# A change to a kernel

A Trainium2 kernel in raw Bass. Each change is traced through the code before it is run; then its result is given, and at the end why.

## The inputs

From the reference program:

~~~python
kernel_name = 'mk_cond_resid_d2_seqx_r8_08b205'
~~~

The reference program's inputs, by name, type and shape:

~~~text
x: float32 [128, 32, 256]
cond_2048: float32 [128, 256]
L0_cond_W_emb: float32 [256, 512]
L0_cond_b_emb: float32 [512]
L0_cond_g_norm: float32 [256]
L0_cond_W_qkv: float32 [256, 768]
L0_cond_g_q: float32 [16]
L0_cond_g_k: float32 [16]
L0_cond_W_out: float32 [256, 256]
L1_cond_W_ih: float32 [256, 768]
L1_cond_W_hh: float32 [256, 768]
L1_cond_b_ih: float32 [768]
L1_cond_b_hh: float32 [768]
~~~

## The kernel

This version passes the check below. Parts that the changes do not touch are left out, as marked.

~~~python
from contextlib import ExitStack
import concourse.bass as bass
from concourse import mybir
F32 = mybir.dt.float32
F32R = mybir.dt.float32r
ALU = mybir.AluOpType
ACT = mybir.ActivationFunctionType
AX_X = mybir.AxisListType.X
P = 128
B, T, D = 128, 32, 256
HEADS, DH = 16, 16
KC = D // P
GB = P // T
NG = B // GB
HC = HEADS // KC
# ... lines 16 to 24 stand in the diff
    ctx = ExitStack()
    with ctx:
        def sb(name, shape, dt=F32):
            return ctx.enter_context(nc.sbuf_tensor(name, shape, dt))
        def bank(name):
            return ctx.enter_context(nc.psum_tensor(name, [P, BANK], F32))
        def sem(name):
            return ctx.enter_context(nc.semaphore(name))
        ident = sb("ident", [P, P])
# ... lines 34 to 37 left out
        wqkv_hi = sb("wqkv_hi", [P, KC, 3 * D], F32R)
        wqkv_lo = sb("wqkv_lo", [P, KC, 3 * D], F32R)
# ... lines 40 to 57 left out
        x_in = sb("x_in", [P, NG, D])
        square_x = sb("square_x", [P, D])
        xhat = sb("xhat", [P, 2, D])
        xmod = sb("xmod", [P, 2, D])
        xn = sb("xn", [P, 2, D])
        xn_hi = sb("xn_hi", [P, 2, D], F32R)
        xn_lo = sb("xn_lo", [P, 2, D], F32R)
# ... lines 65 to 71 stand in the diff
        newton_b = sb("newton_b", [P, 2, NS])
        rs = sb("rs", [P, 2, NS])
        qkn = sb("qkn", [P, 2, 2 * D])
        kT = sb("kT", [P, 2, D])
        qT = sb("qT", [P, 4, D])
        k_diag = sb("k_diag", [P, 2, KC * GB, HC, T])
        v_diag = sb("v_diag", [P, 4, GB, HEADS, VW])
        row_max = sb("row_max", [P, 2, HEADS])
        logits = sb("logits", [P, 2, HEADS * T])
        probs = sb("probs", [P, 2, HEADS * T])
        probsT = sb("probsT", [P, 2, HEADS, T])
        inv_sum = sb("inv_sum", [P, 2, HEADS])
        o_sb = sb("o_sb", [P, 2, D])
        oT = sb("oT", [P, 2, D])
        oT_hi = sb("oT_hi", [P, 2, D], F32R)
        oT_lo = sb("oT_lo", [P, 2, D], F32R)
        x2 = sb("x2", [P, 2, D])
        x2T = sb("x2T", [P, KC * T * B])
# ... lines 90 to 100 left out
            sizes = {k: v for k, v in zip("abc", shape)}
            return flat.rearrange(f"p ({names}) -> p {names}", **sizes)
        r_g, z_g, omz, rh, npre, n_g, zh, zn = (gru_tile(KC, B) for _ in range(8))
# ... lines 104 to 110 stand in the diff
        vec_loaded = sem("vec_loaded")
        qkv_loaded = sem("qkv_loaded")
        wo_loaded = sem("wo_loaded")
# ... lines 114 to 129 left out
        wo_hi_ready = sem("wo_hi_ready")
        wo_ready = sem("wo_ready")
        wih_hi_ready = sem("wih_hi_ready")
# ... lines 133 to 141 stand in the diff
        rs_ready = sem("rs_ready")
        xhat_ready = sem("xhat_ready")
        xT_ps = sem("xT_ps")
        xmod_ready = sem("xmod_ready")
        xn_ready = sem("xn_ready")
        xn_hi_ready = sem("xn_hi_ready")
        xn_lo_ready = sem("xn_lo_ready")
        qk_ps = sem("qk_ps")
        v_ps = sem("v_ps")
        sq_ready = sem("sq_ready")
        qkn_ready = sem("qkn_ready")
        v_ready = sem("v_ready")
        qkT_ps = sem("qkT_ps")
        kT_ready = sem("kT_ready")
        qT_ready = sem("qT_ready")
        k_diag_ready = [sem("k_diag_ready0"), sem("k_diag_ready1")]
        s_ps = sem("s_ps")
        max_ready = sem("max_ready")
        logits_ready = sem("logits_ready")
        probs_ready = sem("probs_ready")
        probsT_ready = sem("probsT_ready")
        o_ps = sem("o_ps")
        inv_ready = sem("inv_ready")
        o_ready = sem("o_ready")
        oT_ready = sem("oT_ready")
        oT_hi_ready = sem("oT_hi_ready")
        oT_lo_ready = sem("oT_lo_ready")
        w_ps = sem("w_ps")
        x2_ready = sem("x2_ready")
        x2T_ps = sem("x2T_ps")
        x2T_ready = sem("x2T_ready")
# ... lines 173 to 185 left out
        y_ps = sem("y_ps")
        y_ready = sem("y_ready")
        out_done = [sem("out_done0"), sem("out_done1")]
        def group(base, u, lag, count=NG):
            g = base + (u - lag)
            if isinstance(g, int) and not 0 <= g < count:
                return None
            return g
        def later(g, n):
            return not isinstance(g, int) or g >= n
        def spread(g, slot):
            return (g - slot) * (8 * HC) + 16 * HC
        def pipeline(eng, body, last):
            for i in range(FIRST_LOOPED):
                body(i - i % UNROLL, i % UNROLL)
            with eng.Fori(FIRST_LOOPED // UNROLL, NG // UNROLL) as q:
                for u in range(UNROLL):
                    body(q * UNROLL, u)
            for i in range(NG, last + 1):
# ... lines 205 to 211 stand in the diff
        def pair_index(base, n):
            return (base // 4) * 2 + n if isinstance(base, int) else turn[0] * 2 + n
        def has_pair(base, n):
            return not isinstance(base, int) or base // 2 + n < T // 2
        def x2T_pair(u):
            return x2T[:, :].rearrange("p (c u n) -> p c u n", c=KC, n=2 * B)[:, :, u, :]
        turn = [0]
        def gru_steps(eng, body):
# ... lines 220 to 227 left out
        R_COL, Z_COL, IN_COL, HN_COL, SPARE_COL = 0, 2 * B, 0, 2 * B, 3 * B
        block = ctx.enter_context(nc.Block())
        @block.sync
        def _(sp):
# ... lines 232 to 237 left out
            sp.dma_start(stage_w[:, :, :], w_qkv.rearrange("(c p) n -> p c n", p=P)).then_inc(qkv_loaded, 16)
            load_x(1)
            sp.dma_start(stage_wo[:, :, :], w_out.rearrange("(c p) n -> p c n", p=P)).then_inc(wo_loaded, 16)
            load_x(2)
            sp.dma_start(w_hh_sb[:, :, :], w_hh.rearrange("(c p) n -> p c n", p=P)).then_inc(hh_loaded, 16)
            for i in range(3, len(x_loaded)):
                load_x(i)
            sp.wait_ge(wqkv_ready, 1)
# ... lines 246 to 260 stand in the diff
                    sp.wait_ge(x2T_ready, NG)
                    sp.dma_start(out[:, :, :].rearrange("b (u e) d -> b u (e d)", e=2)[:, q * 2 + slot, :],
                                 y_out[:, slot, :, :].rearrange("p e d -> p (e d)")).then_inc(out_done[slot], 16)
            for slot in range(2):
                sp.wait_ge(out_done[slot], 16 * (T // 4))
        @block.gpsimd
        def _(pool):
            pool.memset(ident[:, :], 0.0).then_inc(ident_zero, 1)
# ... lines 269 to 274 stand in the diff
                pool.wait_ge(wih_hi_ready, 1)
                pool.tensor_tensor(wih_lo[:, :, :], stage_w[:, :, :], wih_hi[:, :, :].bitcast(F32),
                                   ALU.subtract).then_inc(wih_ready, 1)
            def body(base, u):
                g = group(base, u, LAG_MOD)
                if g is not None:
                    slot = (u - LAG_MOD) % 2
                    shift = mod_shift[:, :, g, :].unsqueeze(3).broadcast_to([P, KC, GB, T])
                    pool.wait_ge(xmod_ready, g + 1)
                    if later(g, 2):
                        pool.wait_ge(xn_lo_ready, g - 1)
# ... lines 286 to 310 stand in the diff
                pool.tensor_tensor(pair_lo[:, slot, :, :], x2T_pair(u), pair_hi[:, slot, :, :].bitcast(F32),
                                   ALU.subtract).then_inc(pair_lo_ready, 1)
            split_pair(0, 0)
            split_pair(1, 1)
            def step(base, s):
                t = base + s
                for c in range(KC):
# ... lines 318 to 325 stand in the diff
                    pool.wait_ge(y_ps, t - 1)
# ... lines 327 to 332 stand in the diff
            act.dma_start(w_emb_sb[:, :, :], w_emb.rearrange("(c p) n -> p c n", p=P)).then_inc(emb_loaded, 16)
            for row, vector in ((0, b_ih), (6, b_hh), (12, b_emb), (16, g_norm)):
                n = vector.shape[0] // P
                act.dma_start(vec_rows[row:row + n, :], vector.rearrange("(n p) -> n p", p=P)).then_inc(vec_loaded, 16)
            for row, gain in ((18, g_q), (19, g_k)):
                act.dma_start(vec_rows[row:row + 1, :].rearrange("o (h d) -> o h d", d=DH),
                              gain.unsqueeze(0).unsqueeze(0).broadcast_to([1, HC, DH])).then_inc(vec_loaded, 16)
            act.preload_act_table_set("natural_log_exp_and_others")
            act.wait_ge(vec_ps, 1)
            act.copy(vec_cols[:, :], p_o[:, 0:20]).then_inc(vec_cols_ready, 1)
            act.wait_ge(condT_ps, 1)
            act.copy(h[:, 1, :, :], p_w[:, 0:KC * B].rearrange("p (c b) -> p c b", c=KC)).then_inc(condT_ready, 1)
# ... lines 345 to 350 stand in the diff
                    if isinstance(n, int):
# ... lines 352 to 361 stand in the diff
                if g is not None:
                    slot = (u - LAG_PV) % 2
                    act.wait_ge(logits_ready, g + 1)
# ... lines 365 to 448 stand in the diff
            def split_pair(u, slot):
                act.copy(pair_hi[:, slot, :, :], x2T_pair(u)).then_inc(pair_hi_ready, 1)
            split_pair(0, 0)
            split_pair(1, 1)
            def step(base, s):
                t = base + s
                pair_slot, e = s // 2, s % 2
                for c in range(KC):
# ... lines 457 to 463 left out
                    act.activation(omz[:, c, :], z_in, ACT.Sigmoid, bias=bneg[:, KC + c:KC + c + 1],
                                   scale=-1.0).then_inc(omz_ready[c], 1)
# ... lines 466 to 485 stand in the diff
            dve.memset(v_diag[:, :, :, :, :], 0.0).then_inc(diag_clear, 1)
            dve.wait_ge(diag_clear, 1)
            for b in range(GB):
                last = dve.memset(v_diag[T * b:T * b + T, :, b, :, DH:VW], 1.0)
            last.then_inc(ones_ready, 1)
            dve.wait_ge(vec_cols_ready, 1)
            dve.scalar_tensor_tensor(out=gqk[:, :], in0=gq_col, scalar=DH ** -0.5, in1=gk_col,
                                     op0=ALU.mult, op1=ALU.mult).then_inc(vec_ready, 1)
            dve.tensor_scalar(bemb1[:, :], bemb[:, 0:KC], 1.0, None, ALU.add).then_inc(vec_ready, 1)
# ... lines 495 to 508 left out
            def output_weights():
                dve.wait_ge(wo_loaded, 16)
                dve.wait_ge(ident_ready, 1)
                for c in range(KC):
                    last = dve.tensor_tensor(stage_wo[:, c, c * P:c * P + P], stage_wo[:, c, c * P:c * P + P],
                                             ident[:, :], ALU.add)
                last.then_inc(wo_sum, 1)
# ... lines 516 to 518 left out
                dve.tensor_tensor(wo_lo[:, :, :], stage_wo[:, :, :], wo_hi[:, :, :].bitcast(F32),
                                  ALU.subtract).then_inc(wo_ready, 1)
            def gru_biases():
                dve.tensor_tensor(bsum[:, :], bih[:, 0:2 * KC], bhh[:, 0:2 * KC], ALU.add).then_inc(gru_bias, 1)
# ... lines 523 to 545 stand in the diff
                    dve.wait_ge(xT_ps, g + 1)
                    if later(g, 2):
                        dve.wait_ge(xn_ready, g - 1)
                    dve.tensor_tensor(xmod[:, slot, :].rearrange("p (c b t) -> p c b t", c=KC, b=GB),
# ... lines 550 to 620 stand in the diff
                for c in range(KC):
                    xnh = gru_bank(pair_slot, c, 1)
                    dve.wait_ge(r_ready[c], t + 1)
                    dve.scalar_tensor_tensor(out=rh[:, c, :], in0=xnh[:, HN_COL:HN_COL + B],
                                             scalar=bhh[:, 2 * KC + c:2 * KC + c + 1], in1=r_g[:, c, :],
                                             op0=ALU.add, op1=ALU.mult).then_inc(rh_ready[c], 1)
# ... lines 627 to 632 stand in the diff
                    dve.wait_ge(zh_ready[c], t + 1)
                    if later(t, 2):
# ... lines 635 to 640 stand in the diff
                terms = [(a[c], w[c]) for c in range(KC) for a, w in ((hi, whi), (hi, wlo), (lo, whi))]
                for i, (a, w) in enumerate(terms):
                    last = pe.matmul(dst, a, w, start=start and i == 0, stop=i == len(terms) - 1,
                                     skip_group_check=True)
                return last
            pe.wait_ge(ident_ready, 1)
            pe.wait_ge(vec_loaded, 16 * 6)
            pe.transpose(p_o[:, 0:20], vec_rows[:, :], ident[0:20, 0:20]).then_inc(vec_ps, 1)
            pe.wait_ge(cond_loaded, 16)
            for c in range(KC):
                last = pe.transpose(p_w[:, c * B:c * B + B], cond_sb[:, c * P:c * P + P], ident[:, :])
            last.then_inc(condT_ps, 1)
            pe.wait_ge(condT_ready, 1)
            pe.wait_ge(emb_loaded, 16)
            for m in range(2 * KC):
                for c in range(KC):
# ... lines 657 to 696 stand in the diff
                        .then_inc(w_ps, 1)
                g = group(base, u, LAG_PV)
                if g is not None:
                    pe.wait_ge(probsT_ready, g + 1)
                    pe.wait_ge(v_ready, g + 1)
                    if later(g, 1):
                        pe.wait_ge(o_ready, g)
                    for hq in range(HEADS // 4):
                        for j in range(4):
                            c, e = hq // 2, hq % 2
                            head = HC * c + 2 * j + e
                            dst = p_o[32 * j:32 * j + 32, 0:GB * HEADS // 4 * VW]\
                                .rearrange("p (b n f) -> p b n f", b=GB, f=VW)[:, :, hq, :]
# ... lines 710 to 748 stand in the diff
            def input_gates(slot, c, part):
                xhi = [pair_hi[:, slot, k, :] for k in range(KC)]
                xlo = [pair_lo[:, slot, k, :] for k in range(KC)]
                for name, col in ((("r", R_COL), ("z", Z_COL)), (("n", IN_COL),))[part]:
                    whi, wlo = gate(wih_hi, name, c), gate(wih_lo, name, c)
                    dst = gru_bank(slot, c, part)[:, col:col + 2 * B]
                    products(dst, whi, wlo, xhi, xlo, start=name != "z")
            def state_gates(s, c, k):
# ... lines 757 to 759 left out
                for name, dst in (("z", rz[:, Z_COL + e * B:Z_COL + e * B + B]), ("n", xnh[:, HN_COL:HN_COL + B]),
                                  ("r", rz[:, R_COL + e * B:R_COL + e * B + B])):
                    last = pe.matmul(dst, gate(w_hh_sb, name, c)[k], moving, start=name == "n" and k == 0,
# ... lines 763 to 820 left out
~~~

## The check

Each version is built for the chip and then run in the instruction-level simulator with its race detector on. The run must end, and the outputs must be finite and agree with the reference within bounds. A version can fail by a data race, a semaphore race, a deadlock, NaN or inf, wrong values, a read of memory that it has not written, or a refusal by the build. The simulator fills memory that was never written with NaN and refuses most reads of bytes that still belong to an earlier tile.

## Change 1, to the kernel above

~~~diff
--- before.py
+++ after.py
@@ -16,9 +16,16 @@
 BANK = 512
 VW = DH + 1
 RMS_EPS = 1e-6
-LAG_X, LAG_MOD, LAG_QKV, LAG_S, LAG_PV, LAG_OUT = 0, 1, 2, 4, 5, 6
+LAG_X = 0
+LAG_MOD = 1
+LAG_QK = 2
+LAG_V = LAG_QKT = 3
+LAG_S = 5
+LAG_PV = 6
+LAG_OUT = 7
+LAG_X2T = 8
 UNROLL = 4
-FIRST_LOOPED = 8
+FIRST_LOOPED = 12
 def adaptive_attention_gru(
     nc: bass.Bass, x, cond, w_emb, b_emb, g_norm, w_qkv, g_q, g_k, w_out, w_ih, w_hh, b_ih, b_hh, out,
 ):
@@ -65,7 +72,8 @@
         NS = 2 * HEADS + 1
         square_qk = sb("square_qk", [P, 2 * D])
         ss = sb("ss", [P, 2, NS])
-        ms = sb("ms", [P, 2, NS])
+        ms4 = sb("ms4", [P, 2, NS])
+        threes = sb("threes", [P, NS])
         ln_ms = sb("ln_ms", [P, 2, NS])
         rs0 = sb("rs0", [P, 2, NS])
         newton_a = sb("newton_a", [P, 2, NS])
@@ -104,7 +112,9 @@
         yT = gru_tile(2, KC, B)
         y_out = gru_tile(2, 2, D)
         banks = [bank(f"bank{i}") for i in range(8)]
-        p_xT, p_qk, p_v, p_qkT, p_s, p_o, p_w, p_x2T = banks
+        p_xT, p_vx2, p_qkT, p_s, p_o, p_w = banks[0:6]
+        p_qk = banks[6:8]
+        p_x2T, p_v = p_vx2[:, 0:D], p_vx2[:, D:2 * D]
         x_loaded = [sem(f"x_loaded{i}") for i in range(8)]
         cond_loaded = sem("cond_loaded")
         emb_loaded = sem("emb_loaded")
@@ -133,9 +143,10 @@
         wih_ready = sem("wih_ready")
         gru_bias = sem("gru_bias")
         gru_bias_ready = sem("gru_bias_ready")
+        threes_ready = sem("threes_ready")
         ssx_ready = sem("ssx_ready")
         ssqk_ready = sem("ssqk_ready")
-        ms_ready = sem("ms_ready")
+        ms4_ready = sem("ms4_ready")
         ln_ready = sem("ln_ready")
         rs0_ready = sem("rs0_ready")
         newton_step = sem("newton_step")
@@ -205,7 +216,7 @@
                 body(i - i % UNROLL, i % UNROLL)
         def norm_columns(n):
             if isinstance(n, int):
-                return (0 if n >= LAG_QKV else NS - 1), (NS if n < NG else NS - 1)
+                return (0 if n >= LAG_QK else NS - 1), (NS if n < NG else NS - 1)
             return 0, NS
         def gru_bank(pair_slot, chunk, part):
             return banks[4 * pair_slot + 2 * chunk + part]
@@ -246,15 +257,15 @@
             sp.dma_start(stage_w[:, :, :], w_ih.rearrange("(c p) n -> p c n", p=P)).then_inc(ih_loaded, 16)
             sp.wait_ge(ones_ready, 1)
             def body(base, u):
-                g = group(base, u, LAG_QKV)
-                if g is not None:
-                    slot = (u - LAG_QKV) % 2
+                g = group(base, u, LAG_QKT)
+                if g is not None:
+                    slot = (u - LAG_QKT) % 2
                     sp.wait_ge(kT_ready, g + 1)
                     for hd in range(HC):
                         rows = slice(DH * hd, DH * hd + DH)
                         sp.dma_start(k_diag[rows, slot, :, hd, :],
                                      kT[rows, slot, :].rearrange("p (j k) -> p j k", k=T)).then_inc(k_diag_ready[slot], 16)
-            pipeline(sp, body, NG - 1 + LAG_QKV)
+            pipeline(sp, body, NG - 1 + LAG_QKT)
             with sp.Fori(0, T // 4) as q:
                 for slot in range(2):
                     sp.wait_ge(y_ready, q * 4 + 2 * slot + 2)
@@ -269,6 +280,7 @@
             pool.wait_ge(ident_zero, 1)
             pool.affine_select(out=ident[:, :], in_=ident[:, :], compare_op=ALU.not_equal, fill=1.0, base=0,
                                pattern=[[-1, P]], channel_multiplier=1).then_inc(ident_ready, 1)
+            LATE_WEIGHTS = NG
             def split_late_weights():
                 pool.wait_ge(ih_loaded, 16)
                 pool.tensor_copy(wih_hi[:, :, :], stage_w[:, :, :]).then_inc(wih_hi_ready, 1)
@@ -286,25 +298,46 @@
                     pool.tensor_tensor(xn[:, slot, :].rearrange("p (c b t) -> p c b t", c=KC, b=GB),
                                        xmod[:, slot, :].rearrange("p (c b t) -> p c b t", c=KC, b=GB),
                                        shift, ALU.add).then_inc(xn_ready, 1)
-                    pool.wait_ge(xn_hi_ready, g + 1)
-                    if later(g, 2):
-                        pool.wait_ge(v_ps, g - 1)
-                    pool.tensor_tensor(xn_lo[:, slot, :], xn[:, slot, :], xn_hi[:, slot, :].bitcast(F32),
-                                       ALU.subtract).then_inc(xn_lo_ready, 1)
-                g = group(base, u, LAG_PV)
-                if g is not None:
-                    slot = (u - LAG_PV) % 2
-                    pool.wait_ge(oT_hi_ready, g + 1)
-                    if later(g, 2):
-                        pool.wait_ge(w_ps, g - 1)
+                o = group(base, u, LAG_OUT)
+                if o is not None:
+                    slot = (u - LAG_OUT) % 2
+                    pool.wait_ge(oT_hi_ready, o + 1)
+                    if later(o, 2):
+                        pool.wait_ge(w_ps, o - 1)
                     pool.tensor_tensor(oT_lo[:, slot, :].rearrange("p (c b t) -> p b c t", c=KC, b=GB),
                                        oT[:, slot, :].rearrange("p (b c t) -> p b c t", c=KC, b=GB),
                                        oT_hi[:, slot, :].bitcast(F32).rearrange("p (c b t) -> p b c t", c=KC, b=GB),
                                        ALU.subtract).then_inc(oT_lo_ready, 1)
-                if isinstance(base, int) and base + u == LAG_QKV:
+                if g is not None:
+                    slot = (u - LAG_MOD) % 2
+                    pool.wait_ge(xn_hi_ready, g + 1)
+                    if later(g, 2):
+                        pool.wait_ge(v_ps, g - 1)
+                    pool.tensor_tensor(xn_lo[:, slot, :], xn[:, slot, :], xn_hi[:, slot, :].bitcast(F32),
+                                       ALU.subtract).then_inc(xn_lo_ready, 1)
+                n = group(base, u, LAG_X, NG + LAG_QK)
+                if n is not None:
+                    nslot = u % 2
+                    lo, hi = norm_columns(n)
+                    y0, a, b = rs0[:, nslot, lo:hi], newton_a[:, nslot, lo:hi], newton_b[:, nslot, lo:hi]
+                    pool.wait_ge(rs0_ready, n + 1)
+                    pool.tensor_tensor(a, y0, y0, ALU.mult).then_inc(newton_step, 1)
+                    pool.wait_ge(newton_step, 3 * n + 1)
+                    pool.tensor_tensor(b, a, ms4[:, nslot, lo:hi], ALU.mult).then_inc(newton_step, 1)
+                    pool.wait_ge(newton_step, 3 * n + 2)
+                    pool.tensor_tensor(a, threes[:, lo:hi], b, ALU.subtract).then_inc(newton_step, 1)
+                    pool.wait_ge(newton_step, 3 * n + 3)
+                    if later(n, 2):
+                        pool.wait_ge(xhat_ready, min(n - 1, NG) if isinstance(n, int) else n - 1)
+                        if later(n, 2 + LAG_QK):
+                            pool.wait_ge(qkn_ready, n - 1 - LAG_QK)
+                    pool.tensor_tensor(rs[:, nslot, lo:hi], a, y0, ALU.mult).then_inc(rs_ready, 1)
+                if isinstance(base, int) and base + u == LATE_WEIGHTS:
                     split_late_weights()
+            pool.memset(threes[:, :], 3.0).then_inc(threes_ready, 1)
+            pool.wait_ge(threes_ready, 1)
             pool.wait_ge(mod_ready, 1)
-            pipeline(pool, body, NG - 1 + LAG_PV)
+            pipeline(pool, body, NG - 1 + LAG_OUT)
             pool.wait_ge(x2T_ready, NG)
             def split_pair(u, slot):
                 pool.wait_ge(pair_hi_ready, u + 1)
@@ -318,8 +351,6 @@
                     pool.wait_ge(z_ready[c], t + 1)
                     pool.tensor_tensor(zh[:, c, :], z_g[:, c, :], h[:, (s + 1) % 2, c, :],
                                        ALU.mult).then_inc(zh_ready[c], 1)
-                if s % 2 == 1 and has_pair(base, s // 2 + 2):
-                    split_pair(pair_index(base, s // 2 + 2), s // 2)
                 pool.wait_ge(h_ready[0], t + 1)
                 pool.wait_ge(h_ready[1], t + 1)
                 if later(t, 2):
@@ -327,6 +358,8 @@
                 pool.tensor_tensor(yT[:, s % 2, :, :], h[:, s % 2, :, :],
                                    x2T[:, :].rearrange("p (c t b) -> p c t b", c=KC, b=B)[:, :, t, :],
                                    ALU.add).then_inc(yT_ready, 1)
+                if s % 2 == 0 and has_pair(base, s // 2 + 2):
+                    split_pair(pair_index(base, s // 2 + 2), s // 2)
             gru_steps(pool, step)
         @block.scalar
         def _(act):
@@ -345,6 +378,11 @@
             act.wait_ge(qkv_loaded, 16)
             act.copy(wqkv_hi[:, :, :], stage_w[:, :, :]).then_inc(wqkv_hi_ready, 1)
             def body(base, u):
+                m = group(base, u, LAG_MOD)
+                if m is not None:
+                    act.wait_ge(rs_ready, m + 1)
+                    if later(m, 2):
+                        act.wait_ge(xT_ps, m - 1)
                 n = group(base, u, LAG_X)
                 nslot = u % 2
                 if n is not None:
@@ -352,10 +390,10 @@
                         if n % 4 == 0:
                             act.wait_ge(x_loaded[n // 4], 16)
                         if n == FIRST_LOOPED - 1:
-                            for loaded in x_loaded[2:]:
+                            for loaded in x_loaded[FIRST_LOOPED // 4:]:
                                 act.wait_ge(loaded, 16)
                     if later(n, 2):
-                        act.wait_ge(ms_ready, n - 1)
+                        act.wait_ge(ms4_ready, n - 1)
                     if later(n, 1):
                         act.wait_ge(ssx_ready, n)
                 g = group(base, u, LAG_PV)
@@ -365,84 +403,80 @@
                     if later(g, 2):
                         act.wait_ge(probsT_ready, g - 1)
                     act.activation(probs[:, slot, :], logits[:, slot, :], ACT.Exp).then_inc(probs_ready, 1)
+                if m is not None:
+                    mslot = (u - LAG_MOD) % 2
+                    act.activation(xhat[:, mslot, :], x_in[:, m, :], ACT.Copy,
+                                   scale=rs[:, mslot, NS - 1:NS]).then_inc(xhat_ready, 1)
                 if n is not None:
                     act.activation(square_x[:, :], x_in[:, n, :], ACT.Square, scale=(DH / D) ** 0.5,
                                    accum_out=ss[:, nslot, NS - 1:NS]).then_inc(ssx_ready, 1)
-                g = group(base, u, LAG_QKV)
+                g = group(base, u, LAG_QK)
                 if g is not None:
                     act.wait_ge(qk_ps, g + 1)
                     if later(g, 1):
                         act.wait_ge(ssqk_ready, g)
-                    act.activation(square_qk[:, :], p_qk[:, :], ACT.Square).then_inc(sq_ready, 1)
+                    act.activation(square_qk[:, :], p_qk[(u - LAG_QK) % 2][:, :], ACT.Square).then_inc(sq_ready, 1)
+                g = group(base, u, LAG_OUT)
+                if g is not None:
+                    slot = (u - LAG_OUT) % 2
+                    act.wait_ge(oT_ready, g + 1)
+                    if later(g, 2):
+                        act.wait_ge(w_ps, g - 1)
+                    act.copy(oT_hi[:, slot, :].rearrange("p (c b t) -> p b c t", c=KC, b=GB),
+                             oT[:, slot, :].rearrange("p (b c t) -> p b c t", c=KC, b=GB))\
+                       .then_inc(oT_hi_ready, 1)
                 def values(sequences):
                     for b in sequences:
                         rows = slice(T * b, T * b + T)
-                        last = act.copy(v_diag[rows, (u - LAG_QKV) % 4, b, :, 0:DH],
-                                        p_v[rows, 0:D].rearrange("p (h d) -> p h d", h=HEADS))
+                        last = act.copy(v_diag[rows, (u - LAG_V) % 4, b, :, 0:DH],
+                                        p_v[rows, :].rearrange("p (h d) -> p h d", h=HEADS))
                     return last
-                if g is not None:
-                    act.wait_ge(v_ps, g + 1)
-                    if later(g, 4):
-                        act.wait_ge(o_ps, g - 3)
-                    if isinstance(g, int) and g == 0:
+                v = group(base, u, LAG_V)
+                if v is not None:
+                    act.wait_ge(v_ps, v + 1)
+                    if later(v, 4):
+                        act.wait_ge(o_ps, v - 3)
+                    if isinstance(v, int) and v == 0:
                         act.wait_ge(ones_ready, 2)
+                d = group(base, u, LAG_X2T)
+                if d is not None:
+                    act.wait_ge(x2T_ps, d + 1)
+                if v is not None:
                     values(range(0, 2))
-                n = group(base, u, LAG_X, NG + LAG_QKV)
+                if d is not None:
+                    act.copy(x2T[:, :].rearrange("p (c t g b) -> p c t g b", c=KC, t=T, b=GB)[:, :, :, d, :],
+                             p_x2T.rearrange("p (c b t) -> p c t b", c=KC, b=GB)).then_inc(x2T_ready, 1)
+                if m is not None:
+                    slot = (u - LAG_MOD) % 2
+                    act.wait_ge(xn_ready, m + 1)
+                    if later(m, 2):
+                        act.wait_ge(v_ps, m - 1)
+                    act.copy(xn_hi[:, slot, :], xn[:, slot, :]).then_inc(xn_hi_ready, 1)
+                n = group(base, u, LAG_X, NG + LAG_QK)
                 if n is not None:
                     lo, hi = norm_columns(n)
-                    act.wait_ge(ms_ready, n + 1)
-                    act.activation(ln_ms[:, nslot, lo:hi], ms[:, nslot, lo:hi], ACT.Ln).then_inc(ln_ready, 1)
+                    act.wait_ge(ms4_ready, n + 1)
+                    act.activation(ln_ms[:, nslot, lo:hi], ms4[:, nslot, lo:hi], ACT.Ln).then_inc(ln_ready, 1)
                     act.wait_ge(ln_ready, n + 1)
                     if later(n, 2):
                         act.wait_ge(rs_ready, n - 1)
                     act.activation(rs0[:, nslot, lo:hi], ln_ms[:, nslot, lo:hi], ACT.Exp,
                                    scale=-0.5).then_inc(rs0_ready, 1)
-                if g is not None:
+                if v is not None:
                     values(range(2, GB)).then_inc(v_ready, 1)
-                n = group(base, u, LAG_X)
-                if n is not None:
-                    act.wait_ge(rs_ready, n + 1)
-                    if later(n, 2):
-                        act.wait_ge(xT_ps, n - 1)
-                g = group(base, u, LAG_MOD)
-                if g is not None:
-                    slot = (u - LAG_MOD) % 2
-                    if later(g, 2):
-                        act.wait_ge(v_ps, g - 1)
-                    act.wait_ge(xn_ready, g + 1)
-                    act.copy(xn_hi[:, slot, :], xn[:, slot, :]).then_inc(xn_hi_ready, 1)
-                if n is not None:
-                    act.activation(xhat[:, nslot, :], x_in[:, n, :], ACT.Copy,
-                                   scale=rs[:, nslot, NS - 1:NS]).then_inc(xhat_ready, 1)
-                g = group(base, u, LAG_QKV)
-                if g is not None:
-                    slot = (u - LAG_QKV) % 2
+                g = group(base, u, LAG_QKT)
+                if g is not None:
+                    slot = (u - LAG_QKT) % 2
                     act.wait_ge(qkT_ps, g + 1)
                     if later(g, 2):
                         act.wait_ge(k_diag_ready[slot], spread(g - 2, slot))
-                    act.copy(kT[:, (u - LAG_QKV) % 2, :], p_qkT[:, D:2 * D]).then_inc(kT_ready, 1)
+                    act.copy(kT[:, slot, :], p_qkT[:, D:2 * D]).then_inc(kT_ready, 1)
                     if later(g, 4):
                         act.wait_ge(s_ps, g - 3)
-                d = group(base, u, LAG_OUT)
-                if d is not None:
-                    act.wait_ge(x2T_ps, d + 1)
-                if g is not None:
-                    act.activation(qT[:, (u - LAG_QKV) % 4, :], p_qkT[:, 0:D], ACT.Copy,
+                    act.activation(qT[:, (u - LAG_QKT) % 4, :], p_qkT[:, 0:D], ACT.Copy,
                                    scale=gqk[:, 0:1]).then_inc(qT_ready, 1)
-                if d is not None:
-                    act.copy(x2T[:, :].rearrange("p (c t g b) -> p c t g b", c=KC, t=T, b=GB)[:, :, :, d, :],
-                             p_x2T[:, 0:D].rearrange("p (c b t) -> p c t b", c=KC, b=GB)).then_inc(x2T_ready, 1)
-                g = group(base, u, LAG_PV)
-                if g is not None:
-                    slot = (u - LAG_PV) % 2
-                    act.wait_ge(oT_ready, g + 1)
-                    if later(g, 2):
-                        act.wait_ge(w_ps, g - 1)
-                    act.copy(oT_hi[:, slot, :].rearrange("p (c b t) -> p b c t", c=KC, b=GB),
-                             oT[:, slot, :].rearrange("p (b c t) -> p b c t", c=KC, b=GB))\
-                       .then_inc(oT_hi_ready, 1)
             act.wait_ge(vec_ready, 1)
-            pipeline(act, body, NG - 1 + LAG_OUT)
+            pipeline(act, body, NG - 1 + LAG_X2T)
             act.preload_act_table(ACT.Sigmoid)
             act.wait_ge(gru_bias_ready, 1)
             act.wait_ge(x2T_ready, NG)
@@ -466,20 +500,9 @@
                     act.wait_ge(npre_ready[c], t + 1)
                     act.activation(n_g[:, c, :], npre[:, c, :], ACT.Tanh,
                                    bias=bih[:, 2 * KC + c:2 * KC + c + 1]).then_inc(n_ready[c], 1)
-                    if c == 0 and s % 2 == 1 and has_pair(base, s // 2 + 2):
-                        split_pair(pair_index(base, s // 2 + 2), s // 2)
-                if later(t, 1):
-                    store_step(t - 1, (s - 1) % 4, 1 - pair_slot)
-            def store_step(t, s, pair_slot):
-                act.wait_ge(y_ps, t + 1)
-                if s % 2 == 0 and later(t, 4):
-                    act.wait_ge(out_done[s // 2], (t - s) * 4)
-                for c in range(KC):
-                    last = act.copy(y_out[:, s // 2, s % 2, c * P:c * P + P],
-                                    gru_bank(pair_slot, c, 1)[:, SPARE_COL:SPARE_COL + P])
-                last.then_inc(y_ready, 1)
+                if e == 0 and has_pair(base, s // 2 + 2):
+                    split_pair(pair_index(base, s // 2 + 2), s // 2)
             gru_steps(act, step)
-            store_step(T - 1, 3, 0)
         @block.vector
         def _(dve):
             dve.memset(k_diag[:, :, :, :, :], 0.0).then_inc(ones_ready, 1)
@@ -523,23 +546,30 @@
                 dve.wait_ge(gru_bias, 1)
                 dve.tensor_scalar(bneg[:, :], bsum[:, :], -1.0, None, ALU.mult).then_inc(gru_bias_ready, 1)
             def body(base, u):
+                o = group(base, u, LAG_OUT)
+                if o is not None:
+                    slot = (u - LAG_OUT) % 2
+                    o_heads = p_o[:, 0:GB * HEADS // 4 * VW].rearrange("p (n f) -> p n f", f=VW)
+                    dve.wait_ge(o_ps, o + 1)
+                    dve.reciprocal(inv_sum[:, slot, :], o_heads[:, :, DH]).then_inc(inv_ready, 1)
+                    dve.wait_ge(inv_ready, o + 1)
+                    dve.tensor_tensor(o_sb[:, slot, :].rearrange("p (n d) -> p n d", d=DH), o_heads[:, :, 0:DH],
+                                      inv_sum[:, slot, :].unsqueeze(2).broadcast_to([P, HEADS, DH]),
+                                      ALU.mult).then_inc(o_ready, 1)
                 g = group(base, u, LAG_PV)
                 if g is not None:
                     slot = (u - LAG_PV) % 2
-                    s_heads = p_s[:, :].rearrange("p (h k) -> p h k", h=HEADS)
-                    dve.wait_ge(s_ps, g + 1)
-                    dve.tensor_reduce(row_max[:, slot, :], s_heads, AX_X, ALU.max).then_inc(max_ready, 1)
-                    dve.wait_ge(max_ready, g + 1)
-                    if later(g, 2):
-                        dve.wait_ge(probs_ready, g - 1)
-                    dve.tensor_tensor(logits[:, slot, :].rearrange("p (h k) -> p h k", h=HEADS), s_heads,
-                                      row_max[:, slot, :].unsqueeze(2).broadcast_to([P, HEADS, T]),
-                                      ALU.subtract).then_inc(logits_ready, 1)
                     dve.wait_ge(probs_ready, g + 1)
                     if later(g, 2):
                         dve.wait_ge(o_ps, g - 1)
                     dve.transpose(probsT[:, slot, :, :].rearrange("p h q -> p (h q)"), probs[:, slot, :])\
                        .then_inc(probsT_ready, 1)
+                if o is not None:
+                    slot = (u - LAG_OUT) % 2
+                    dve.wait_ge(o_ready, o + 1)
+                    if later(o, 2):
+                        dve.wait_ge(oT_lo_ready, o - 1)
+                    dve.transpose(oT[:, slot, :], o_sb[:, slot, :]).then_inc(oT_ready, 1)
                 g = group(base, u, LAG_MOD)
                 if g is not None:
                     slot = (u - LAG_MOD) % 2
@@ -550,71 +580,67 @@
                                       p_xT[:, 0:D].rearrange("p (c b t) -> p c b t", c=KC, b=GB),
                                       mod_scale[:, :, g, :].unsqueeze(3).broadcast_to([P, KC, GB, T]),
                                       ALU.mult).then_inc(xmod_ready, 1)
-                g = group(base, u, LAG_QKV)
+                g = group(base, u, LAG_QKT)
+                if g is not None:
+                    slot = (u - LAG_QKT) % 2
+                    dve.wait_ge(rs_ready, g + LAG_QK + 1)
+                    if later(g, 2):
+                        dve.wait_ge(qkT_ps, g - 1)
+                    dve.tensor_tensor(qkn[:, slot, :].rearrange("p (h d) -> p h d", d=DH),
+                                      p_qk[slot][:, :].rearrange("p (h d) -> p h d", d=DH),
+                                      rs[:, (u - 1) % 2, 0:2 * HEADS].unsqueeze(2).broadcast_to([P, 2 * HEADS, DH]),
+                                      ALU.mult).then_inc(qkn_ready, 1)
+                g = group(base, u, LAG_QK)
                 nslot = u % 2
                 if g is not None:
                     dve.wait_ge(sq_ready, g + 1)
                     dve.tensor_reduce(ss[:, nslot, 0:2 * HEADS],
                                       square_qk[:, :].rearrange("p (h d) -> p h d", d=DH),
                                       AX_X, ALU.add).then_inc(ssqk_ready, 1)
-                n = group(base, u, LAG_X, NG + LAG_QKV)
+                n = group(base, u, LAG_X, NG + LAG_QK)
                 if n is not None:
                     lo, hi = norm_columns(n)
                     if g is not None:
                         dve.wait_ge(ssqk_ready, g + 1)
                     if lo < NS - 1 < hi or g is None:
                         dve.wait_ge(ssx_ready, n + 1)
-                    dve.tensor_scalar(ms[:, nslot, lo:hi], ss[:, nslot, lo:hi], 1.0 / DH, RMS_EPS,
-                                      ALU.mult, ALU.add).then_inc(ms_ready, 1)
-                d = group(base, u, LAG_OUT)
-                if d is not None:
+                    if later(n, 2):
+                        dve.wait_ge(rs_ready, n - 1)
+                    dve.tensor_scalar(ms4[:, nslot, lo:hi], ss[:, nslot, lo:hi], 4.0 / DH, 4.0 * RMS_EPS,
+                                      ALU.mult, ALU.add).then_inc(ms4_ready, 1)
+                g = group(base, u, LAG_S)
+                s_heads = p_s[:, :].rearrange("p (h k) -> p h k", h=HEADS)
+                if g is not None:
+                    slot = (u - LAG_S) % 2
+                    dve.wait_ge(s_ps, g + 1)
+                    dve.tensor_reduce(row_max[:, slot, :], s_heads, AX_X, ALU.max).then_inc(max_ready, 1)
+                if o is not None:
                     slot = (u - LAG_OUT) % 2
-                    dve.wait_ge(w_ps, d + 1)
-                    if later(d, 2):
-                        dve.wait_ge(x2T_ps, d - 1)
-                    dve.tensor_tensor(x2[:, slot, :], p_w[:, 0:D], x_in[:, d, :], ALU.add).then_inc(x2_ready, 1)
-                if n is not None:
-                    y0, a, b = rs0[:, nslot, lo:hi], newton_a[:, nslot, lo:hi], newton_b[:, nslot, lo:hi]
-                    dve.wait_ge(rs0_ready, n + 1)
-                    dve.scalar_tensor_tensor(out=a, in0=y0, scalar=-0.5, in1=y0, op0=ALU.mult,
-                                             op1=ALU.mult).then_inc(newton_step, 1)
-                    dve.wait_ge(newton_step, 2 * n + 1)
-                    dve.tensor_tensor(b, a, ms[:, nslot, lo:hi], ALU.mult).then_inc(newton_step, 1)
-                    dve.wait_ge(newton_step, 2 * n + 2)
-                    if later(n, 2) and n_has_x(n - 2):
-                        dve.wait_ge(xhat_ready, n - 1)
-                    dve.scalar_tensor_tensor(out=rs[:, nslot, lo:hi], in0=b, scalar=1.5, in1=y0, op0=ALU.add,
-                                             op1=ALU.mult).then_inc(rs_ready, 1)
-                if g is not None:
-                    slot = (u - LAG_QKV) % 2
-                    dve.wait_ge(rs_ready, n + 1)
-                    if later(g, 2):
-                        dve.wait_ge(qkT_ps, g - 1)
-                    dve.tensor_tensor(qkn[:, slot, :].rearrange("p (h d) -> p h d", d=DH),
-                                      p_qk[:, :].rearrange("p (h d) -> p h d", d=DH),
-                                      rs[:, nslot, 0:2 * HEADS].unsqueeze(2).broadcast_to([P, 2 * HEADS, DH]),
-                                      ALU.mult).then_inc(qkn_ready, 1)
-                g = group(base, u, LAG_PV)
-                if g is not None:
-                    slot = (u - LAG_PV) % 2
-                    o_heads = p_o[:, 0:GB * HEADS // 4 * VW].rearrange("p (n f) -> p n f", f=VW)
-                    dve.wait_ge(o_ps, g + 1)
-                    dve.reciprocal(inv_sum[:, slot, :], o_heads[:, :, DH]).then_inc(inv_ready, 1)
-                    dve.wait_ge(inv_ready, g + 1)
-                    dve.tensor_tensor(o_sb[:, slot, :].rearrange("p (n d) -> p n d", d=DH), o_heads[:, :, 0:DH],
-                                      inv_sum[:, slot, :].unsqueeze(2).broadcast_to([P, HEADS, DH]),
-                                      ALU.mult).then_inc(o_ready, 1)
-                    dve.wait_ge(o_ready, g + 1)
-                    if later(g, 2):
-                        dve.wait_ge(oT_lo_ready, g - 1)
-                    dve.transpose(oT[:, slot, :], o_sb[:, slot, :]).then_inc(oT_ready, 1)
-                if isinstance(base, int) and base + u == LAG_QKV:
+                    dve.wait_ge(w_ps, o + 1)
+                    if later(o, 2):
+                        dve.wait_ge(x2T_ps, o - 1)
+                    dve.tensor_tensor(x2[:, slot, :], p_w[:, 0:D], x_in[:, o, :], ALU.add).then_inc(x2_ready, 1)
+                if g is not None:
+                    slot = (u - LAG_S) % 2
+                    dve.wait_ge(max_ready, g + 1)
+                    if later(g, 2):
+                        dve.wait_ge(probs_ready, g - 1)
+                    dve.tensor_tensor(logits[:, slot, :].rearrange("p (h k) -> p h k", h=HEADS), s_heads,
+                                      row_max[:, slot, :].unsqueeze(2).broadcast_to([P, HEADS, T]),
+                                      ALU.subtract).then_inc(logits_ready, 1)
+                if isinstance(base, int) and base + u == LAG_QK:
                     output_weights()
-                if isinstance(base, int) and base + u == LAG_QKV + 1:
+                if isinstance(base, int) and base + u == LAG_QK + 1:
                     gru_biases()
-            def n_has_x(n):
-                return not isinstance(n, int) or n < NG
             pipeline(dve, body, NG - 1 + LAG_OUT)
+            def store_step(t, s, pair_slot):
+                dve.wait_ge(y_ps, t + 1)
+                if s % 2 == 0 and later(t, 4):
+                    dve.wait_ge(out_done[s // 2], (t - s) * 4)
+                for c in range(KC):
+                    last = dve.tensor_copy(y_out[:, s // 2, s % 2, c * P:c * P + P],
+                                    gru_bank(pair_slot, c, 1)[:, SPARE_COL:SPARE_COL + P])
+                last.then_inc(y_ready, 1)
             def step(base, s):
                 t = base + s
                 pair_slot, e = s // 2, s % 2
@@ -627,6 +653,8 @@
                     dve.wait_ge(rh_ready[c], t + 1)
                     dve.tensor_tensor(npre[:, c, :], xnh[:, IN_COL + e * B:IN_COL + e * B + B], rh[:, c, :],
                                       ALU.add).then_inc(npre_ready[c], 1)
+                    if c == KC - 1 and later(t, 1):
+                        store_step(t - 1, (s - 1) % 4, 1 - pair_slot)
                     dve.wait_ge(n_ready[c], t + 1)
                     dve.tensor_tensor(zn[:, c, :], omz[:, c, :], n_g[:, c, :], ALU.mult).then_inc(zn_ready[c], 1)
                     dve.wait_ge(zn_ready[c], t + 1)
@@ -635,6 +663,7 @@
                         dve.wait_ge(yT_ready, t - 1)
                     dve.tensor_tensor(h[:, s % 2, c, :], zn[:, c, :], zh[:, c, :], ALU.add).then_inc(h_ready[c], 1)
             gru_steps(dve, step)
+            store_step(T - 1, 3, 0)
         @block.tensor
         def _(pe):
             def products(dst, hi, lo, whi, wlo, start=True):
@@ -657,40 +686,79 @@
                     last = pe.matmul(p_s[:, m * B:m * B + B], w_emb_sb[:, c, m * P:m * P + P], h[:, 1, c, :],
                                      start=c == 0, stop=c == KC - 1)
             last.then_inc(emb_ps, 1)
+            def projection_input(u, lag):
+                slot = (u - lag) % 2
+                return ([xn_hi[:, slot, c * P:c * P + P] for c in range(KC)],
+                        [xn_lo[:, slot, c * P:c * P + P] for c in range(KC)])
             def body(base, u):
-                g = group(base, u, LAG_QKV)
-                if g is not None:
-                    slot = (u - LAG_QKV) % 2
-                    hi = [xn_hi[:, slot, c * P:c * P + P] for c in range(KC)]
-                    lo = [xn_lo[:, slot, c * P:c * P + P] for c in range(KC)]
+                g = group(base, u, LAG_QK)
+                if g is not None:
                     pe.wait_ge(xn_lo_ready, g + 1)
                     if isinstance(g, int) and g == 0:
                         pe.wait_ge(wqkv_ready, 1)
-                    if later(g, 1):
-                        pe.wait_ge(qkn_ready, g)
-                    products(p_qk[:, :], hi, lo, [wqkv_hi[:, c, 0:2 * D] for c in range(KC)],
+                    if later(g, 2):
+                        pe.wait_ge(qkn_ready, g - 1)
+                    hi, lo = projection_input(u, LAG_QK)
+                    products(p_qk[(u - LAG_QK) % 2][:, :], hi, lo, [wqkv_hi[:, c, 0:2 * D] for c in range(KC)],
                              [wqkv_lo[:, c, 0:2 * D] for c in range(KC)]).then_inc(qk_ps, 1)
-                    if later(g, 1):
-                        pe.wait_ge(v_ready, g)
-                    products(p_v[:, 0:D], hi, lo, [wqkv_hi[:, c, 2 * D:3 * D] for c in range(KC)],
-                             [wqkv_lo[:, c, 2 * D:3 * D] for c in range(KC)]).then_inc(v_ps, 1)
                 g = group(base, u, LAG_MOD)
                 if g is not None:
-                    slot = (u - LAG_MOD) % 2
                     pe.wait_ge(xhat_ready, g + 1)
                     if later(g, 1):
                         pe.wait_ge(xmod_ready, g)
                     for c in range(KC):
-                        last = pe.transpose(p_xT[:, c * P:c * P + P], xhat[:, slot, c * P:c * P + P], ident[:, :])
+                        last = pe.transpose(p_xT[:, c * P:c * P + P], xhat[:, (u - LAG_MOD) % 2, c * P:c * P + P],
+                                            ident[:, :])
                     last.then_inc(xT_ps, 1)
-                d = group(base, u, LAG_OUT)
+                g = group(base, u, LAG_V)
+                d = group(base, u, LAG_X2T)
+                if not isinstance(base, int):
+                    pe.wait_ge(v_ready, g)
+                elif base + u > LAG_V:
+                    pe.wait_ge(v_ready, min(base + u - LAG_V, NG))
                 if d is not None:
+                    if later(d, 1):
+                        pe.wait_ge(x2T_ready, d)
+                    pe.wait_ge(x2_ready, d + 1)
+                    for c in range(KC):
+                        last = pe.transpose(p_x2T[:, c * P:c * P + P], x2[:, (u - LAG_X2T) % 2, c * P:c * P + P],
+                                            ident[:, :])
+                    last.then_inc(x2T_ps, 1)
+                if g is not None:
+                    hi, lo = projection_input(u, LAG_V)
+                    products(p_v, hi, lo, [wqkv_hi[:, c, 2 * D:3 * D] for c in range(KC)],
+                             [wqkv_lo[:, c, 2 * D:3 * D] for c in range(KC)]).then_inc(v_ps, 1)
+                g = group(base, u, LAG_S)
+                if g is not None:
+                    slot = (u - LAG_S) % 2
+                    pe.wait_ge(k_diag_ready[slot], spread(g, slot))
+                    pe.wait_ge(qT_ready, g + 1)
+                    if later(g, 1):
+                        pe.wait_ge(logits_ready, g)
+                    for c in range(KC):
+                        for b in range(GB):
+                            last = pe.matmul(p_s[T * b:T * b + T, c * D:c * D + D],
+                                             qT[:, (u - LAG_S) % 4, c * P + T * b:c * P + T * b + T],
+                                             k_diag[:, slot, GB * c + b, :, :].rearrange("p h k -> p (h k)"),
+                                             start=True, stop=True)
+                    last.then_inc(s_ps, 1)
+                g = group(base, u, LAG_QKT)
+                if g is not None:
+                    slot = (u - LAG_QKT) % 2
+                    pe.wait_ge(qkn_ready, g + 1)
+                    if later(g, 1):
+                        pe.wait_ge(qT_ready, g)
+                    for m in range(2 * KC):
+                        last = pe.transpose(p_qkT[:, m * P:m * P + P], qkn[:, slot, m * P:m * P + P], ident[:, :])
+                    last.then_inc(qkT_ps, 1)
+                g = group(base, u, LAG_OUT)
+                if g is not None:
                     slot = (u - LAG_OUT) % 2
-                    pe.wait_ge(oT_lo_ready, d + 1)
-                    if isinstance(d, int) and d == 0:
+                    pe.wait_ge(oT_lo_ready, g + 1)
+                    if isinstance(g, int) and g == 0:
                         pe.wait_ge(wo_ready, 1)
-                    if later(d, 1):
-                        pe.wait_ge(x2_ready, d)
+                    if later(g, 1):
+                        pe.wait_ge(x2_ready, g)
                     products(p_w[:, 0:D], [oT_hi[:, slot, c * P:c * P + P] for c in range(KC)],
                              [oT_lo[:, slot, c * P:c * P + P] for c in range(KC)],
                              [wo_hi[:, c, :] for c in range(KC)], [wo_lo[:, c, :] for c in range(KC)])\
@@ -710,39 +778,8 @@
                             last = pe.matmul(dst, probsT[:, (u - LAG_PV) % 2, head, :],
                                              v_diag[:, (u - LAG_PV) % 4, :, head, :], start=True, stop=True)
                     last.then_inc(o_ps, 1)
-                g = group(base, u, LAG_S)
-                if g is not None:
-                    slot = (u - LAG_S) % 2
-                    pe.wait_ge(k_diag_ready[slot], spread(g, slot))
-                    pe.wait_ge(qT_ready, g + 1)
-                    if later(g, 1):
-                        pe.wait_ge(logits_ready, g)
-                    for c in range(KC):
-                        for b in range(GB):
-                            last = pe.matmul(p_s[T * b:T * b + T, c * D:c * D + D],
-                                             qT[:, (u - LAG_S) % 4, c * P + T * b:c * P + T * b + T],
-                                             k_diag[:, (u - LAG_S) % 2, GB * c + b, :, :].rearrange("p h k -> p (h k)"),
-                                             start=True, stop=True)
-                    last.then_inc(s_ps, 1)
-                g = group(base, u, LAG_QKV)
-                if g is not None:
-                    slot = (u - LAG_QKV) % 2
-                    pe.wait_ge(qkn_ready, g + 1)
-                    if later(g, 1):
-                        pe.wait_ge(qT_ready, g)
-                    for m in range(2 * KC):
-                        last = pe.transpose(p_qkT[:, m * P:m * P + P], qkn[:, slot, m * P:m * P + P], ident[:, :])
-                    last.then_inc(qkT_ps, 1)
-                if d is not None:
-                    slot = (u - LAG_OUT) % 2
-                    pe.wait_ge(x2_ready, d + 1)
-                    if later(d, 1):
-                        pe.wait_ge(x2T_ready, d)
-                    for c in range(KC):
-                        last = pe.transpose(p_x2T[:, c * P:c * P + P], x2[:, slot, c * P:c * P + P], ident[:, :])
-                    last.then_inc(x2T_ps, 1)
             pe.wait_ge(mod_ready, 1)
-            pipeline(pe, body, NG - 1 + LAG_OUT)
+            pipeline(pe, body, NG - 1 + LAG_X2T)
             def gate(weights, name, c):
                 col = "rzn".index(name) * D + c * P
                 return [weights[:, k, col:col + P] for k in range(KC)]
~~~

### Trace

1. Hunks in order.
- Lags split: QK 2, V and QKT 3, S 5, PV 6, OUT 7, X2T 8; `FIRST_LOOPED` 12.
- `ms` becomes `ms4`; new `threes`.
- Banks: `p_qk` takes banks 6 and 7; `p_x2T` and `p_v` share bank 1.
- Semaphores `threes_ready`, `ms4_ready`.
- `norm_columns` uses LAG_QK.
- SP: `k_diag` DMAs at LAG_QKT.
- Pool: `oT_lo` at LAG_OUT, Newton step moved in, late weights at iteration 32, memset of `threes`.
- Pool GRU: `split_pair` moved to even s, after `yT`.
- Act body reordered; `x_loaded[3:]`.
- Act GRU: `split_pair` at `e == 0`; `store_step` removed.
- DVE body reordered; `store_step` added.
- PE body reordered, to iteration 39.

2. Loop range. Fori(3, 8) covers i = 12..31. In the loop the smallest group is d = 12 − 8 = 4, so every symbolic `later` holds. Act waits `x_loaded[0..2]` at n = 0, 4, 8 and the rest at n = 11. All loads are covered.

3. Newton arithmetic. ms4 = 4·ms, so y0 = (4ms)^-0.5 = rs/2, b = y0²·ms4 ≈ 1, and (3 − b)·y0 ≈ rs. With y = 2·y0 this is y(1.5 − 0.5·ms·y²), the old formula. There are three `newton_step` increments per n, matching 3n+1..3n+3. All operands are in SBUF, legal for GpSimd. `threes` is written and waited on before the pipeline. Overwriting `a` for n+2 follows `rs0_ready` n+3, which Act raises after `act.wait_ge(rs_ready, n - 1)`, that is rs_ready ≥ n+1.

4. `rs` slots. Act's `xhat` for m reads slot m%2, written at n = m; it waits `rs_ready, m + 1`. `qkn` for g at i = g+3 reads slot (u−1)%2 = (g+2)%2, written at n = g+2, and waits `g + LAG_QK + 1` = g+3. Overwrite at n waits `xhat_ready` n−1 (m = n−2 done) and `qkn_ready` n−3 (g = n−4 done). At n = 33: min(32, 32) and 30, both reachable. DVE's new `rs_ready, n - 1` protects `ms4` from Pool's read, and from the Ln read that precedes it.

5. `p_qk`. PE writes bank g%2 after `qkn_ready, g - 1`. Act's Square read of g precedes DVE's `qkn` read of g through sq_ready, ssqk, ms4, rs. One engine holds each bank at a time.

6. Shared bank 1. The Trainium skill, "PSUM — Partial Sum Buffer", states that two engines on one bank × quadrant collide even at disjoint columns. At iteration i PE waits `v_ready` ≥ i−3 (Act's copies of v = i−4 done) and `x2T_ready` ≥ d (copy of d−1 done), then writes x2T(d), then v. Act at i waits `v_ps, v + 1` and `x2T_ps, d + 1` before any read of the bank. For i ≤ 7 only `v_ready` applies; for i ≥ 35 `min(…, NG)` = 32. At i = 35..39 only x2T remains. `start=True` clears bits, not data, and nothing accumulates across the two regions. `v_ready` rides on the last copy on a FIFO engine. Closed.

7. Deadlock in one iteration i. DVE: o_ps(i−7) comes from PE's end of i−1. probsT needs Act's probs, which needs logits from DVE i−1. oT follows. xmod needs xT, from xhat, from rs of Pool i−1. Pool: xn after xmod, `oT_lo` after Act's `oT_hi` (after Square, which needs PE's first block, which needs `xn_lo` from i−1). Act then waits `v_ps` and `x2T_ps`; PE reaches them needing only i−1 results and xhat. Act's `xn_hi` needs xn; its `v_ps, m - 1` (v = i−3) is already met. Ln needs ms4, which DVE issues after qkn and ssqk. PE: S needs `k_diag` from i−2; qkT needs qkn and `qT_ready` g from Act i−1; w needs `oT_lo`; DVE's x2 follows. Act's kT waits qkT and `s_ps, g - 3` (S of g−4, done at i−2). No cycle.

8. Slot reuse. `xn_lo` for g waits `v_ps, g - 1`, the v product of g−2 in the same iteration, ahead of any PE wait on it. `v_diag` for v waits o_ps of v−4, PV at i−1. `k_diag` slot of g is written at i = g+3; the last reader S(g−2) runs at the same i. SP waits `kT_ready`, Act waits `qkT_ps` g+1, and PE issues S(g−2) before qkT(g); matmuls finish in program order per the Trainium skill, "TensorE: Matmul & The Clock Gate". `o_sb` and `inv_sum` rewrites for o follow `o_ps`, and the DVE waits on later own increments. `row_max` is two slots, with `max_ready` waits between. The removed DVE waits all reappear in the moved blocks.

9. GRU `split_pair` timing. Act now overwrites `pair_hi[:, s // 2]` at the end of even step s with pair s//2+2. The PE readers, `input_gates`, write both steps of a pair at once (`col:col + 2 * B`), so the pair in that slot was consumed before Act saw step t's `npre_ready` for both c. Act's copy is after those waits. Pool's `pair_lo` write follows `pair_hi_ready, u + 1`, hence the same chain; the previous Pool read of that `pair_hi` slot precedes `pair_lo_ready`, which PE needed. Counts: t = 0 gives pair 2, t = 2 pair 3, t = 28 is refused by `has_pair` when static. The PE GRU lines are left out, as is `gru_steps`.

10. Pool ordering in GRU. At even t Pool issues `yT(t)`, then waits `pair_hi_ready`, which Act raises after the Tanh of c = 1, before h(t) could even be ready. Pool's split for pair 2 is now at the end of t = 0, earlier than before (middle of t = 1). No new blocking.

11. `store_step` on DVE. At step t, c = 1, after `npre`, DVE waits `y_ps` ≥ t. That needs yT(t−1) from Pool, which needs h(t−1), done. Formerly Act waited the same count after the Tanh of c = 1, which is after the same `npre`; PE raising y_ps(t−1) must not need h(t). If PE issued the y transpose after waiting on h(t) for step t+1, DVE would hang before h(t, 1). The PE lines are left out; this is not decided by printed code. The wait `out_done`, (t−s)·4 = 16 at t = 4, needs y_ready 2 from DVE at step 2, earlier.

12. Bank read by `store_step`: `1 - pair_slot`, part 1. For t = 1: pair_slot 0, reads banks 5, 7; final call reads slot 0 for t−1 = 31, whose next pair_slot would be 0 for s = 0 giving 1. For t = 3 (store of 2): pair_slot 1, bank slot 0; store of 3 at t = 4 uses slot 1; the final store of 31 uses 0. These arguments equal the removed Act code exactly, and `y_ps` and `y_ready` counts are unchanged, so the producer sees the same protocol. DVE may read PSUM in fp32. Act no longer reads part-1 banks in the printed lines, which removes one engine from them.

13. Weighing. No printed line shows a fault. The riskiest printed new access is bank 1 shared by `p_v` and `p_x2T`, closed by `pe.wait_ge(v_ready, …)` with `x2T_ready, d` and Act's two waits before reading. Remaining risk is the earlier `store_step` position against unprinted PE code. The forecast is a pass.

Verdict before the run: it passes the check (chance of passing: 62 in 100).

### Result

The version passed the check.

## Why change 1 passed

A near version failed with a data race:

~~~text
PsumBankConflict: PSUM bank conflict (core 0): DVE READ(bank0) and the earlier PE WRITE(bank0) both use PSUM bank 0, partitions 0-31, and nothing orders them: the earlier instruction is PE instruction #183 and engine DVE is only synchronized with PE instructions through #181.
Prior Instruction I-2846 :  PE Matmult out=[dt.float32@bank0_set+384:[[512, 128], [1, 128]]] in=[dt.float32@ident_set:[[128, 128], [1, 128]], dt.float32@x2_set+128:[[512, 128], [1, 128]]] start_tensor_calc=True stop_tensor_calc=True is_transpose=True tile_size=(128, 128) tile_position=(0, 0)  update:S[x2T_ps]++1
[cut]
~~~

From that version to this one (the hunks that bear on the fault; 3 others are left out):

~~~diff
--- before.py
+++ after.py
@@ -113,7 +113,7 @@
         y_out = gru_tile(2, 2, D)
         banks = [bank(f"bank{i}") for i in range(8)]
-        p_T, p_v, p_qkT, p_s, p_o, p_w = banks[0:6]
+        p_xT, p_vx2, p_qkT, p_s, p_o, p_w = banks[0:6]
         p_qk = banks[6:8]
-        p_xT, p_x2T = p_T[:, 0:D], p_T[:, D:2 * D]
+        p_x2T, p_v = p_vx2[:, 0:D], p_vx2[:, D:2 * D]
         x_loaded = [sem(f"x_loaded{i}") for i in range(8)]
         cond_loaded = sem("cond_loaded")
@@ -445,5 +439,12 @@
                     if isinstance(v, int) and v == 0:
                         act.wait_ge(ones_ready, 2)
+                d = group(base, u, LAG_X2T)
+                if d is not None:
+                    act.wait_ge(x2T_ps, d + 1)
+                if v is not None:
                     values(range(0, 2))
+                if d is not None:
+                    act.copy(x2T[:, :].rearrange("p (c t g b) -> p c t g b", c=KC, t=T, b=GB)[:, :, :, d, :],
+                             p_x2T.rearrange("p (c b t) -> p c t b", c=KC, b=GB)).then_inc(x2T_ready, 1)
                 if m is not None:
                     slot = (u - LAG_MOD) % 2
@@ -577,5 +578,5 @@
                         dve.wait_ge(xn_ready, g - 1)
                     dve.tensor_tensor(xmod[:, slot, :].rearrange("p (c b t) -> p c b t", c=KC, b=GB),
-                                      p_xT.rearrange("p (c b t) -> p c b t", c=KC, b=GB),
+                                      p_xT[:, 0:D].rearrange("p (c b t) -> p c b t", c=KC, b=GB),
                                       mod_scale[:, :, g, :].unsqueeze(3).broadcast_to([P, KC, GB, T]),
                                       ALU.mult).then_inc(xmod_ready, 1)
@@ -702,22 +703,21 @@
                              [wqkv_lo[:, c, 0:2 * D] for c in range(KC)]).then_inc(qk_ps, 1)
                 g = group(base, u, LAG_MOD)
-                d = group(base, u, LAG_X2T)
-                if g is not None or d is not None:
-                    if isinstance(base, int):
-                        i = base + u
-                        if i > LAG_MOD:
-                            pe.wait_ge(xmod_ready, min(i - LAG_MOD, NG))
-                        if i > LAG_X2T:
-                            pe.wait_ge(x2T_ready, i - LAG_X2T)
-                    else:
+                if g is not None:
+                    pe.wait_ge(xhat_ready, g + 1)
+                    if later(g, 1):
                         pe.wait_ge(xmod_ready, g)
-                        pe.wait_ge(x2T_ready, d)
-                if g is not None:
-                    pe.wait_ge(xhat_ready, g + 1)
                     for c in range(KC):
                         last = pe.transpose(p_xT[:, c * P:c * P + P], xhat[:, (u - LAG_MOD) % 2, c * P:c * P + P],
                                             ident[:, :])
                     last.then_inc(xT_ps, 1)
+                g = group(base, u, LAG_V)
+                d = group(base, u, LAG_X2T)
+                if not isinstance(base, int):
+                    pe.wait_ge(v_ready, g)
+                elif base + u > LAG_V:
+                    pe.wait_ge(v_ready, min(base + u - LAG_V, NG))
                 if d is not None:
+                    if later(d, 1):
+                        pe.wait_ge(x2T_ready, d)
                     pe.wait_ge(x2_ready, d + 1)
                     for c in range(KC):
~~~

The riskiest place is the one PSUM bank that must now hold two results, since `p_qk` takes `banks[6:8]`. The Trainium skill, "PSUM — Partial Sum Buffer", states that two engines that access one bank × quadrant at once collide even at disjoint columns.

The near version put `p_xT` and `p_x2T` in bank 0. The message names a PE transpose of `x2` into `bank0_set+384`, the second chunk of `p_x2T`, which raises `x2T_ps`. The DVE read is cut off; it is likely the `xmod` product on `p_xT`. In this version its only PE wait is `dve.wait_ge(xT_ps, g + 1)`, and no shown hunk alters its waits. That count is raised before the x2 transposes of the same iteration. Message and skill page agree.

This version gives `p_xT` its own bank and pairs `p_x2T` with `p_v`, so ScalarE is the only printed pipeline reader. ScalarE passes both `act.wait_ge(v_ps, v + 1)` and `act.wait_ge(x2T_ps, d + 1)` before `values(range(0, 2))`. PE passes the `v_ready` wait and `pe.wait_ge(x2T_ready, d)` before its next writes to the bank. At iteration 12, PE waits for counts 9 and 4, ScalarE for 10 and 5. Not run on the chip.

The trace in hindsight. Step 6 decided it.

Looked at again:
- Step 12, "For t = 1: pair_slot 0, reads banks 5, 7; final call reads slot 0" is right, and "Act no longer reads part-1 banks" holds for the printed lines, which is all it claims.
- Step 10, "for pair 2 is now at the end of t = 0, earlier than before (middle of t = 1)" holds.
- Step 9, "t = 28 is refused by `has_pair`": correct, 14 + 2 is not below 16.

False, without bearing on the verdict:
- Step 7, "Act's kT waits qkT and `s_ps, g - 3`": the kT copy waits for `qkT_ps` and `k_diag_ready`; the `s_ps` wait stands after it and guards the qT copy.
- Step 10, "before h(t) could even be ready": ScalarE's `pair_hi` copy and DVE's `zn` and `h` both follow the same Tanh, and nothing printed orders the copy before h(t).

Steps 9, 11 and 12 rested on left-out PE and `gru_steps` lines. The pass settles step 11's hang doubt in the simulator only.

To carry over. When a change packs two results into one PSUM bank, list every engine that reads either part. Check that each reader waits for every PE write to that bank in the iteration that does not itself wait for the read, that PE waits for all reads before writing again, and that reads of the bank by two engines are ordered.
